# A change to a kernel

A Trainium2 kernel in raw Bass. Each change is traced through the code before it is run; then its result is given, and at the end why.

## The kernel

This version passes the check below. Parts that the changes do not touch are left out, as marked.

~~~python
from contextlib import ExitStack
import numpy as np
import concourse.bass as bass
from concourse import mybir
F32 = mybir.dt.float32
BF16 = mybir.dt.bfloat16
ACT = mybir.ActivationFunctionType
ALU = mybir.AluOpType
ds = bass.ds
P = 128
CM = 64
ROWS = 8
HALF = ROWS // 2
BANK = 512
CREDIT = 3
# ... lines 16 to 18 left out
TAPS = [(0, 0), (0, -1), (0, 1), (-1, 0), (1, 0), (-1, -1), (-1, 1), (1, -1), (1, 1)]
TERM_TAPS = (1, 2)
VECTOR_TAPS = (3, 4, 5, 6)
CHAIN = 1 + len(TERM_TAPS) + len(VECTOR_TAPS)
# ... lines 23 to 30 left out
def pipelined(eng, count, stages):
    deepest = max(lag for lag, _ in stages)
    def step(t, parity, whole):
        for lag, stage in stages:
            if whole or 0 <= t - lag < count:
                stage(t - lag, (parity - lag) % 2)
    start = min(deepest + 1, count)
    pairs = (count - 1 - start) // 2
    for t in range(start):
        step(t, t % 2, False)
    if pairs >= 2:
        with eng.Fori(0, pairs, 1) as k:
            for u in range(2):
                step(2 * k + (start + u), (start + u) % 2, True)
        start += 2 * pairs
    for t in range(start, count + deepest):
        step(t, t % 2, False)
def build(nc, t, out):
    B, _, S, _ = t["x"].shape
    NB = S // ROWS
    N = S * S
    BLK = ROWS * S
    HC = HALF * S
    SP = S + 2
    NT = BLK // P
    REGION = max(SP * SP, 25 * BLK // 2)
# ... lines 57 to 63 stand in the diff
        return i * (NB * each) + (b * each + step)
    def landed(i, b, p):
        return i * (8 * NB) + (b * 8 + (16 - 8 * p))
    ctx = ExitStack()
    with ctx:
        def sb(name, shape, dt=F32):
            return ctx.enter_context(nc.sbuf_tensor(name, shape, dt))
        def sem(name):
            return ctx.enter_context(nc.semaphore(name))
# ... lines 73 to 78 stand in the diff
        def padded(k):
            return R[k][:, 0:SP * SP].rearrange("p (h w) -> p h w", w=SP)
        def flat(k, b):
            return R[k][:, ds(BLK * b, BLK)]
# ... lines 83 to 89 stand in the diff
            return R[k][:, n * BLK:(n + 1) * BLK]
        def halves(ap):
            return ap.rearrange("p (a c) -> p a c", a=2)
        def by_rows(ap):
            return ap.rearrange("p (a r w) -> p a r w", a=2, w=S)
        names = {}
        def mat(name, cols=P, rows=P, dt=F32):
            names[name] = sb("m_" + name, [rows, cols], dt)
            return names[name]
# ... lines 99 to 106 left out
        same_half = mat("same_half")
        dwl1 = mat("dwl1")
        w_dt = [mat(f"w_dt{n}") for n in range(2)]
        w_B = [mat(f"w_B{n}") for n in range(2)]
        w_C = [mat(f"w_C{n}") for n in range(2)]
# ... lines 112 to 121 stand in the diff
        kv, kv_rot, kmean = mat("kv"), mat("kv_rot"), mat("kmean")
# ... lines 123 to 132 stand in the diff
            at[name] = width
            width += groups[name] if name in groups else 1
        host_width = at[CHIP_COLS[0]]
        cols = sb("cols", [P, width])
        def col(name, n=0, rows=slice(0, P)):
            return cols[rows, at[name] + n:at[name] + n + 1]
        def tap_weight(conv, tap):
            return col("taps", 9 * convs.index(conv) + tap_column(tap))
# ... lines 141 to 152 stand in the diff
            block_signals.append((s, owner))
            return s
        setup_loaded = sem("setup_loaded")
        late_loaded = sem("late_loaded")
        setup_vec = sem("setup_vec")
        setup_act = sem("setup_act")
        setup_pe = sem("setup_pe")
        ready = sem("ready")
# ... lines 161 to 172 left out
        b_act = signal("b_act", "a")
        c_sets = []
# ... lines 175 to 186 left out
        d_norm = signal("d_norm", "v")
        d_gate = signal("d_gate", "g")
# ... lines 189 to 195 stand in the diff
        e2_conv = signal("e2_conv", "p")
        e2_sum = signal("e2_sum", "v")
# ... lines 198 to 220 left out
        f2_log = signal("f2_log", "a")
        f2_z = signal("f2_z", "a")
# ... lines 223 to 230 stand in the diff
        f2_out = signal("f2_out", "p")
# ... lines 232 to 238 stand in the diff
        g_fc2 = signal("g_fc2", "p")
        g_x3 = signal("g_x3", "v")
# ... lines 241 to 252 left out
        borders = sem("borders")
        term_done = {n: sem(f"term_done{n}") for n in TERM_TAPS}
        tap_done = [sem(f"tap_done{n}") for n in range(CHAIN)]
# ... lines 256 to 265 left out
        def all_done(eng, i, *signals):
            eng.wait_ge(ready, 1)
            for s in signals:
                k = 4 if s is g_fc1 or s is g_gelu else 1
                eng.wait_ge(s, i * (NB * k) + (NB + CREDIT) * k)
# ... lines 271 to 276 left out
        xp_r = R[1][0:RANK, 0:4 * P]
        dt_r = R[1][0:RANK, 512:512 + 4 * P]
        bc_r = R[1][0:2, 1024:1024 + 4 * P]
        half_ones = R[1][0:2, 1536:1664]
        ones_row = R[1][0:1, 1664:1792]
# ... lines 282 to 287 stand in the diff
        loads = [
            (ident[:, :], t["c_ident"]), (cen128[:, :], t["c_cen128"]), (avg128[:, :], t["c_avg128"]),
# ... lines 290 to 302 left out
        for conv in shifted:
            for q in range(4):
                c0 = at["taps"] + 9 * convs.index(conv) + 6 * (q % 2)
# ... lines 306 to 312 left out
        for sweep in range(2):
# ... lines 314 to 320 left out
        def by_row(ap):
            return ap.rearrange("p (r w) -> p r w", w=S)
        def is_first(b):
            return isinstance(b, int) and b == 0
        def following(b):
            return b if isinstance(b, int) and b == NB - 1 else b + 1
# ... lines 327 to 342 left out
        def shifted_rows(p):
            return work[:, 6 * BLK + p * REP:6 * BLK + (p + 1) * REP]
# ... lines 345 to 357 left out
        def sweep_block(sweep, b):
            return b if sweep == 0 else b * (-1) + (NB - 1)
        block = ctx.enter_context(nc.Block())
        @block.sync
        def _(sp):
# ... lines 363 to 369 left out
            sp.wait_ge(ready, 1)
            with sp.Fori(0, B, 1) as i:
                def load_x(b, p):
                    sp.wait_ge(l0_high, done(i, b - 2))
                    sp.dma_start(x_tile[p], t["x"][ds(i, 1), :, ds(ROWS * b, ROWS), :]
                                 .rearrange("a c h w -> (a c) (h w)")).then_inc(x_in[p], 16)
                def load_tok_table(b, p):
                    sp.wait_ge(f1_kc, done(i, b - 2))
# ... lines 378 to 395 stand in the diff
                    sp.dma_start(R[3][:, 2 * p * BLK:(2 * p + 2) * BLK],
                                 t["tab_ch"][ds(b, 1), :, :].rearrange("a p n -> (a p) n")).then_inc(f2_tab[p], 16)
                def store(b, p):
                    sp.wait_ge(h_scale, done(i, b))
                    sp.dma_start(out[ds(i, 1), :, ds(ROWS * b, ROWS), :].rearrange("a c h w -> (a c) (h w)"),
# ... lines 401 to 406 stand in the diff
                    load_shifted(b, b)
                all_done(sp, i, f1_kv)
                for b in range(2):
                    load_ch_table(b, b)
                pipelined(sp, NB - 2, [(0, lambda b, p: load_ch_table(b + 2, p)), (0, lambda b, p: load_shifted(b + 2, p))])
                pipelined(sp, NB, [(0, store)])
            for p in range(2):
                sp.wait_ge(h_store[p], 16 + B * NB // 2 * 16)
        @block.gpsimd
        def _(g):
            credit(g, "g")
            g.wait_ge(ready, 1)
            with g.Fori(0, B, 1) as i:
# ... lines 420 to 427 left out
                def first_sum(b, p):
# ... lines 429 to 431 left out
                    g.tensor_tensor(tile(4 + p), tile(p), tile(2 + p), ALU.add).then_inc(b_taps[0], 1)
                pipelined(g, NB, [(1, first_sum)])
                for sweep in range(2):
# ... lines 435 to 441 stand in the diff
                        y = flat(3, sweep_block(sweep, b))
                        g.wait_ge(c["hc"], done(i, b))
                        g.tensor_tensor(y, y, tile(4 + p), ALU.add).then_inc(c["y"], 1)
                    if sweep == 0:
# ... lines 446 to 448 left out
                def gate(b, p):
                    z = flat(1, b)[0:CM]
                    g.wait_ge(d_norm, done(i, b))
                    g.tensor_tensor(z, tile(2 + p)[0:CM], z, ALU.mult).then_inc(d_gate, 1)
# ... lines 453 to 470 stand in the diff
                    if isinstance(b, int) and b == 0:
                        g.tensor_copy(region_tile(3, 10), tile(p)).then_inc(f1_ksum, 1)
                    else:
                        g.wait_ge(f1_ksum, done(i, b - 1))
                        g.tensor_tensor(region_tile(3, 10), region_tile(3, 10), tile(p), ALU.add).then_inc(f1_ksum, 1)
# ... lines 476 to 486 left out
                taps = [add_term("cpe2", tap) for tap in TERM_TAPS]
# ... lines 488 to 492 left out
        def _(a):
# ... lines 494 to 503 left out
            with a.Fori(0, B, 1) as i:
# ... lines 505 to 513 left out
                def silu_z(b, p):
                    a.wait_ge(a_mm, done(i, b))
                    a.activation(pad_rows(3, b, slice(CM, P), up=1), rows_of(pair(3))[CM:P], ACT.Identity,
                                 bias=col("xc_b", rows=slice(CM, P)))
# ... lines 518 to 520 left out
                def silu_u(b, p):
# ... lines 522 to 524 left out
                    a.activation(turned.rearrange("p (a r) w -> p a r w", a=2), rows_of(pair(2 * p))[CM:P], ACT.Silu,
                                 bias=col("l1_cb", rows=slice(CM, P))).then_inc(b_act, 1)
# ... lines 527 to 535 left out
                for sweep in range(2):
                    c = c_sets[sweep]
                    def soft(b, p):
# ... lines 539 to 541 left out
                        if sweep == 1 and is_first(b):
                            a.wait_ge(c_sets[0]["du"], done(i, NB - 1))
# ... lines 544 to 552 stand in the diff
                        a.wait_ge(c["step"], done(i, b))
                        a.wait_ge(c["hc" if sweep == 0 else "y"], done(i, b - 2))
                        a.activation(tile(4 + p), tile(p), ACT.Exp, scale=col(f"l1_A{sweep}")).then_inc(c["decay"], 1)
# ... lines 556 to 561 left out
                def squares(b, p):
# ... lines 563 to 565 left out
                def root(b, p):
# ... lines 567 to 573 left out
                def first_tap(conv, k, tile_of, free):
                    def stage(b, p):
                        free(b)
                        a.activation(by_row(tile_of(p)), prow(k, b), ACT.Identity, scale=tap_weight(conv, TAPS[0]),
                                     bias=col(conv + "_b")).then_inc(tap_done[0], 1)
# ... lines 579 to 585 stand in the diff
                def term(conv, n, k, used):
                    def stage(b, p):
# ... lines 588 to 594 stand in the diff
                def squares(b, p):
                    a.wait_ge(e1["yc"], done(i, b))
                    a.wait_ge(e1["tn"], done(i, b - 2))
                    a.activation(halves(tile(2 + p)), pair(2 + 2 * p), ACT.Square).then_inc(e1["sq"], 1)
                def root(b, p):
                    a.wait_ge(e1["var"], done(i, b))
# ... lines 601 to 617 stand in the diff
                    a.activation(by_row(region_tile(3, p)), prow(0, b), ACT.Copy).then_inc(f1_stage, 1)
                def key_exp(b, p):
# ... lines 620 to 641 left out
                def lepe_centre(b, p):
                    a.wait_ge(f2_lepe, done(i, b - 2))
                    a.activation(by_row(tile(4 + p)), prow(0, b), ACT.Identity, scale=tap_weight("lepe", TAPS[0]),
                                 bias=col("lepe_b")).then_inc(f2_centre, 1)
# ... lines 646 to 657 left out
                    def stage(b, p):
                        a.wait_ge(g_fc1, steps(i, b, 4, 4 * CREDIT + j + 1))
                        a.activation(halves(tile(4 + j)), pair(0), ACT.Gelu, bias=col("fc1_o", j)).then_inc(g_gelu, 1)
# ... lines 661 to 675 left out
        def _(pe):
# ... lines 677 to 692 left out
            for j in range(4):
                last = pe.matmul(psum[:, 3, 4 + j:5 + j], raw_fc1[:, P * j:P * (j + 1)], col("n2_b"), start=True, stop=True)
            last.then_inc(setup_pe, 1)
            pe.wait_ge(ready, 1)
            def product(bank, terms):
                for s in range(2):
                    for n, (weights, moving) in enumerate(terms):
                        last = pe.matmul(psum[:, bank + s, 0:HC], weights[:, :], moving(s),
                                         start=(n == 0), stop=(n == len(terms) - 1))
                return last
            def flat_rows(k, b):
                return lambda s: R[k][:, ds(BLK * b + HC * s, HC)]
            def image_rows(k, b, dh=0, dw=0):
# ... lines 706 to 713 stand in the diff
                    pe.wait_ge(l0_relu, done(i, b - 1))
                    product(0, [(ph_a, lambda s: high[p][:, 1 + HALF * s:1 + HALF * (s + 1), :]),
# ... lines 716 to 718 left out
                def xz(b, p):
# ... lines 720 to 723 left out
                    product(5, [(w_z, image_rows(0, b))]).then_inc(a_mm, 1)
                pipelined(pe, NB, [(3, xz), (0, l0)])
                def l1_conv(b, p):
                    pe.wait_ge(b_act, done(i, b - 2))
                    pe.wait_ge(b_taps[3], done(i, b))
                    product(2 * p, [(dwl1, image_rows(3, b, *scan_tap(5))), (same_half, static(tile(6 + p)))])\
                        .then_inc(b_mm, 1)
                pipelined(pe, NB, [(3, l1_conv)])
# ... lines 732 to 749 stand in the diff
                    pe.wait_ge(d_turned, done(i, b))
                    product(2 * p, [(cen64, static(tile(4 + p)))]).then_inc(d_yc, 1)
                def var(b, p):
                    pe.wait_ge(d_sq, done(i, b))
                    pe.wait_ge(d_log, done(i, b - 1))
                    product(4, [(avg128, static(tile(p)))]).then_inc(d_var, 1)
                def l1_out(b, p):
                    pe.wait_ge(d_gate, done(i, b))
                    pe.wait_ge(d_out, done(i, b - 1))
                    product(6, [(w_l1out, flat_rows(1, b))]).then_inc(d_mm, 1)
# ... lines 760 to 767 stand in the diff
                    product(2 + 2 * p, [(cen128, image_rows(1, b))]).then_inc(e1["yc"], 1)
                def var(b, p):
                    pe.wait_ge(e1["sq"], done(i, b))
                    pe.wait_ge(e1["log"], done(i, b - 1))
                    product(6, [(avg128, static(tile(2 + p)))]).then_inc(e1["var"], 1)
                all_done(pe, i, d_norm)
                pipelined(pe, NB, [(3, centre), (4, var), (1, convolve)])
                def in_act(b, p):
                    pe.wait_ge(e2_ti, done(i, b - 1))
                    pe.wait_ge(e2_act, done(i, b - 1))
# ... lines 778 to 788 stand in the diff
                    pe.wait_ge(f1_bias, done(i, b - 2))
                    pe.wait_ge(f1_vT, done(i, b - 2))
                    for n in range(NT):
                        tokens = region_tile(3, p)[:, P * n:P * (n + 1)]
                        pe.matmul(kin[:, n, 0:P], tokens, w_k[:, :], start=True, stop=True)
                        last = pe.transpose(kin[:, n, P:2 * P], tokens, ident[:, :])
                    last.then_inc(f1_mm, 1)
                def kv_sum(b, p):
# ... lines 797 to 799 left out
                    for n in range(NT):
                        first = isinstance(b, int) and b == 0 and n == 0
                        final = isinstance(b, int) and b == NB - 1 and n == NT - 1
                        last = pe.matmul(psum[:, 6, 0:2 * P], tile(4 + p)[:, P * n:P * (n + 1)], kcs(p)[:, n, :],
# ... lines 804 to 807 left out
                acc = region_tile(3, 8)
# ... lines 809 to 813 left out
                for n in range(NT):
                    last = pe.matmul(psum[:, 6, 300:301], region_tile(3, 10)[:, P * n:P * (n + 1)], col("one"),
# ... lines 816 to 830 left out
                def attend(b, p):
# ... lines 832 to 834 left out
                    for s in range(2):
                        pe.matmul(psum[:, 4 + s, 0:HC], kv[:, :], static(region_tile(3, 4 + p))(s), start=True, stop=False)
                        last = pe.matmul(psum[:, 4 + s, 0:HC], kv_rot[:, :], static(region_tile(3, 6 + p))(s), start=False,
                                         stop=False)
# ... lines 839 to 853 stand in the diff
                    product(6, [(w_out, static(tile(2 + p)))]).then_inc(f2_out, 1)
                pipelined(pe, NB, [(0, query), (1, denominator), (2, attend), (3, project), (2, convolve)])
                def g_centre(b, p):
                    pe.wait_ge(g_t, done(i, b))
                    pe.wait_ge(g_tn, done(i, b - 1))
                    product(2, [(cen128, flat_rows(3, b))]).then_inc(g_yc, 1)
# ... lines 860 to 863 left out
                def up(j):
                    def stage(b, p):
                        if j == 0:
                            pe.wait_ge(g_tn, done(i, b))
                        pe.wait_ge(g_gelu, steps(i, b, 4, 4 * CREDIT + j))
                        product(0, [(fc1[:, P * j:P * (j + 1)], flat_rows(2, b))]).then_inc(g_fc1, 1)
                    return stage
                def down(j):
                    def stage(b, p):
                        if j == 0:
                            pe.wait_ge(g_x3, done(i, b - 1))
                        pe.wait_ge(g_gelu, steps(i, b, 4, 4 * CREDIT + j + 1))
                        for s in range(2):
                            last = pe.matmul(psum[:, 4 + s, 0:HC], fc2[:, P * j:P * (j + 1)], static(tile(4 + j))(s),
                                             start=(j == 0), stop=(j == 3))
                        if j == 3:
                            last.then_inc(g_fc2, 1)
# ... lines 881 to 896 left out
        def _(v):
# ... lines 898 to 967 left out
            with v.Fori(0, B, 1) as i:
# ... lines 969 to 1008 left out
                def scan_tap_stage(n):
                    def stage(b, p):
                        sofar = by_row(tile(4 + p))
                        v.wait_ge(b_taps[n - 2], done(i, b))
                        if n == 4:
                            v.wait_ge(b_mm, done(i, b - 2))
                        v.scalar_tensor_tensor(out=by_row(tile(6 + p)) if n == 4 else sofar,
                                               in0=prow(3, b, *scan_tap(n)), scalar=col("l1taps", n), in1=sofar,
                                               op0=ALU.mult, op1=ALU.add).then_inc(b_taps[n - 1], 1)
                    return stage
                pipelined(v, NB, [(2, scan_tap_stage(n)) for n in (2, 3, 4)])
                for sweep in range(2):
                    c = c_sets[sweep]
                    edge = BLK - 1 if sweep == 0 else 0
# ... lines 1023 to 1040 stand in the diff
                        v.wait_ge(c["C"], done(i, b))
                        y = flat(3, b) if sweep == 0 else tile(4 + p)
                        v.tensor_tensor(halves(y), halves(tile(6 + p)), pair(6), ALU.mult).then_inc(c["hc"], 1)
                    pipelined(v, NB, [(3, input_term), (3, scan), (3, outputs), (1, step_size)])
                def rows(b, p):
                    v.wait_ge(d_yc, done(i, b - 2))
                    v.scalar_tensor_tensor(out=tile(4 + p)[0:CM], in0=flat(2, b)[0:CM], scalar=col("Dsum", rows=slice(0, CM)),
                                           in1=flat(3, b)[0:CM], op0=ALU.mult, op1=ALU.add).then_inc(d_rows, 1)
                def normalise(b, p):
# ... lines 1050 to 1052 left out
                def residual(b, p):
                    v.wait_ge(d_mm, done(i, b))
                    for s in range(2):
                        x = prow(0, b, rows=HALF, skip=HALF * s)
                        last = v.scalar_tensor_tensor(out=x, in0=pair(6)[:, s].rearrange("p (r w) -> p r w", w=S),
                                                      scalar=col("cv2_b"), in1=x, op0=ALU.add, op1=ALU.add)
                    last.then_inc(d_out, 1)
# ... lines 1060 to 1087 stand in the diff
                    v.wait_ge(f1_ksum, done(i, b - 2))
                    v.wait_ge(f1_ks, done(i, b - 2))
                    v.tensor_tensor(by_tile(tile(p)), token_psum(p)[:, :, 0:P],
                                    kbias[:, :].unsqueeze(1).broadcast_to((P, NT, P)), ALU.add).then_inc(f1_bias, 1)
# ... lines 1092 to 1108 left out
                v.tensor_copy(region_tile(3, 8)[:, 0:2 * P], psum[:, 6, 0:2 * P]).then_inc(kv_vec, 1)
                v.wait_ge(kv_pe, i * 3 + 1)
                v.tensor_copy(region_tile(3, 9)[:, 0:2 * P], psum[:, 7, 0:2 * P])
                v.tensor_scalar(kmean[:, :], headmask[:, :], psum[:, 6, 300:301], 1.0 / N, ALU.mult, ALU.mult)\
                    .then_inc(kv_vec, 1)
                v.wait_ge(kv_pe, i * 3 + 2)
                v.scalar_tensor_tensor(out=kv[:, :], in0=psum[:, 0, 0:P], scalar=1.0 / N, in1=headmask[:, :],
# ... lines 1116 to 1130 stand in the diff
                def query_phi(b, p):
                    v.wait_ge(f2_exp, done(i, b))
                    v.wait_ge(f2_qs, done(i, b - 2))
                    v.scalar_tensor_tensor(out=halves(tile(p)), in0=pair(0), scalar=col("q_b1"),
                                           in1=halves(region_tile(3, 8 + p)), op0=ALU.add, op1=ALU.max).then_inc(f2_phi, 1)
                def weigh(b, p):
                    v.wait_ge(f2_z, done(i, b))
                    v.tensor_tensor(halves(tile(p)), halves(tile(p)), pair(2), ALU.mult).then_inc(f2_phiz, 1)
                def residual2(b, p):
                    v.wait_ge(f2_out, done(i, b))
                    for s in range(2):
                        x = prow(1, b, rows=HALF, skip=HALF * s)
# ... lines 1143 to 1153 stand in the diff
                    v.wait_ge(g_tap7, done(i, b))
                    v.scalar_tensor_tensor(out=by_row(flat(3, b)), in0=prow(1, b, *TAPS[8]),
                                           scalar=tap_weight("cpe2", TAPS[8]), in1=by_row(chain_tile("cpe2", 2, p)),
                                           op0=ALU.mult, op1=ALU.add).then_inc(g_t, 1)
                def g_normalise(b, p):
                    v.wait_ge(g_rstd, done(i, b))
                    v.tensor_tensor(halves(flat(2, b)), halves(tile(2 + p)), pair(2), ALU.mult).then_inc(g_tn, 1)
# ... lines 1161 to 1164 left out
                taps = [chain_tap(v, i, "cpe2", tap, 1, lambda p: chain_tile("cpe2", 2, p)) for tap in VECTOR_TAPS]
                pipelined(v, NB, [(1, taps[0]), (1, taps[1]), (5, x3), (1, taps[2]), (1, taps[3]), (1, tap_7), (1, tap_8),
                                  (3, g_normalise)])
def constants(S):
# ... lines 1169 to 1176 left out
    half = np.zeros((2, P), f)
# ... lines 1178 to 1241 left out
~~~

## The check

Each version is built for the chip and then run in the instruction-level simulator with its race detector on. The run must end, and the outputs must be finite and agree with the reference within bounds. A version can fail by a data race, a semaphore race, a deadlock, NaN or inf, wrong values, a read of memory that it has not written, or a refusal by the build. The simulator fills memory that was never written with NaN and refuses most reads of bytes that still belong to an earlier tile.

## Change 1, to the kernel above

~~~diff
--- before.py
+++ after.py
@@ -57,7 +57,7 @@
     QUARTER = BLK // 4
     GROUP = HALF * SP
     REP = 4 * GROUP
-    scratch = nc.dram_tensor("scratch", [P, SP * SP], F32).ap()
+    scratch = {c: nc.dram_tensor("scratch_" + c, [P, SP * SP], F32).ap() for c in ("cpe1", "dwc", "lepe")}
     def done(i, b):
         return i * NB + (b + (1 + CREDIT))
     def steps(i, b, each, step):
@@ -73,6 +73,7 @@
         psum = ctx.enter_context(nc.psum_tensor("psum", [P, 8, BANK], F32))
         def pair(bank):
             return psum[:, bank:bank + 2, 0:HC]
+        bu_flat = psum[:, 4:6, :].rearrange("p a c -> p (a c)")[:, 0:BLK]
         def rows_of(ap):
             return ap.rearrange("p a (r w) -> p a r w", w=S)
         R = [sb(f"region{k}", [P, REGION]) for k in range(4)]
@@ -83,7 +84,6 @@
         def prow(k, b, dh=0, dw=0, rows=ROWS, skip=0):
             return padded(k)[:, ds(ROWS * b + (1 + dh + skip), rows), 1 + dw:1 + dw + S]
         work = sb("work", [P, 6 * BLK + 2 * REP])
-        relu_tiles = work[:, 8 * BLK:10 * BLK]
         def tile(n):
             return work[:, n * BLK:(n + 1) * BLK]
         def region_tile(k, n):
@@ -112,10 +112,8 @@
         cen64 = mat("cen64")
         w_l1out = mat("w_l1out")
         convs = ("cpe1", "dwc", "lepe", "cpe2")
-        diag = {c: [mat(f"{c}_{n}") for n in range(9 - CHAIN)] for c in convs if c != "lepe"}
-        shift_mask = mat("shift_mask", 32)
-        reptaps = {"lepe": mat("lepe_reptaps", 12)}
-        shifted = {"lepe": mat("lepe_shifted", 3 * P)}
+        diag = {c: [mat(f"{c}_{n}") for n in range(9 - CHAIN)] for c in convs if c == "cpe2"}
+        shifted = {c: mat(c + "_shifted", 3 * P) for c in convs[:3]}
         w_in, w_act, w_q, w_out = mat("w_in"), mat("w_act"), mat("w_q"), mat("w_out")
         w_k = mat("w_k")
         kbias = mat("kbias")
@@ -123,10 +121,12 @@
         fc1 = mat("fc1", 4 * P)
         fc2 = mat("fc2", 4 * P)
         w3 = mat("w3", 9 * P, dt=BF16)
-        def tapped(i, conv, b):
-            return i * (3 * NB) + (b + (("cpe1", "dwc", "cpe2").index(conv) * NB + 1 + CREDIT))
-        def termed(i, conv, b):
-            return i * (3 * NB) + (b + (("cpe1", "dwc", "cpe2").index(conv) * NB + 1))
+        def tapped(i, b):
+            return i * NB + (b + (1 + CREDIT))
+        def sided(i, conv, b, taps):
+            return i * (6 * NB) + (b * 2 + (convs.index(conv) * 2 * NB + taps))
+        def termed(i, b):
+            return i * NB + (b + 1)
         groups = {"fc1_b": 4, "taps": 36, "l1taps": 6, "l1_D": 4, "fc1_o": 4}
         at, width = {}, 0
         for name in HOST_COLS + CHIP_COLS:
@@ -141,12 +141,12 @@
         def chain_tap(eng, i, conv, n, k, tile_of):
             def stage(b, p):
                 tgt = by_row(tile_of(p))
-                eng.wait_ge(tap_done[n - 1], tapped(i, conv, b))
+                eng.wait_ge(tap_done[n - 1], tapped(i, b))
                 eng.scalar_tensor_tensor(out=tgt, in0=prow(k, b, *TAPS[n]), scalar=tap_weight(conv, TAPS[n]), in1=tgt,
                                          op0=ALU.mult, op1=ALU.add).then_inc(tap_done[n], 1)
             return stage
         def chain_tile(conv, n, p):
-            return region_tile(0, 2 * n + p) if conv == "cpe2" else tile((0, 4, 6)[n] + p)
+            return region_tile(0, 2 * n + p)
         block_signals = []
         def signal(name, owner):
             s = sem(name)
@@ -189,7 +189,8 @@
         d_mm = signal("d_mm", "p")
         d_out = signal("d_out", "v")
         e1 = {k: signal(f"e1_{k}", o) for k, o in (
-            ("conv", "p"), ("t", "v"), ("yc", "p"), ("sq", "a"), ("var", "p"), ("log", "a"), ("rstd", "a"), ("tn", "v"))}
+            ("centre", "a"), ("conv", "p"), ("t", "v"), ("yc", "p"), ("sq", "a"), ("var", "p"), ("log", "a"), ("rstd", "a"), ("tn", "v"))}
+        e2_centre = signal("e2_centre", "a")
         e2_mm = signal("e2_mm", "p")
         e2_ti = signal("e2_ti", "v")
         e2_act = signal("e2_act", "a")
@@ -223,8 +224,6 @@
         f2_num = signal("f2_num", "p")
         f2_phiz = signal("f2_phiz", "v")
         f2_centre = signal("f2_centre", "a")
-        f2_left = signal("f2_left", "v")
-        f2_right = signal("f2_right", "v")
         f2_conv = signal("f2_conv", "p")
         f2_lepe = signal("f2_lepe", "v")
         f2_ta = signal("f2_ta", "g")
@@ -232,7 +231,12 @@
         f2_t2 = signal("f2_t2", "v")
         f2_tab = [sem(f"f2_tab{n}") for n in range(2)]
         v_stored = sem("v_stored")
-        f2_shift_begun = sem("f2_shift_begun")
+        x_stored = [sem(f"x_stored{n}") for n in range(2)]
+        x_shifted = [sem(f"x_shifted{n}") for n in range(2)]
+        ti_stored = [sem(f"ti_stored{n}") for n in range(2)]
+        ti_shifted = [sem(f"ti_shifted{n}") for n in range(2)]
+        shift_begun = sem("shift_begun")
+        side_taps = sem("side_taps")
         v_shifted = [sem(f"v_shifted{n}") for n in range(2)]
         g_fc1 = signal("g_fc1", "p")
         g_gelu = signal("g_gelu", "a")
@@ -282,6 +286,8 @@
         kb_row = R[1][0:1, 1792:1920]
         w3_nat = R[2][:, 0:9 * P]
         w3_T = R[2][:, 9 * P:18 * P]
+        reptaps = {c: R[3][:, 12 * n:12 * n + 12] for n, c in enumerate(shifted)}
+        shift_mask = R[3][:, 64:96]
         raw_in = R[3][:, 128:256]
         raw_act = R[3][:, 256:384]
         raw_fc1 = R[3][:, 384:896]
@@ -378,18 +384,43 @@
                     sp.wait_ge(f1_ks, done(i, b - 2))
                     sp.dma_start(region_tile(3, 6 + p), t["tab_tok"][ds(b, 1), :, :].rearrange("a p n -> (a p) n"))\
                         .then_inc(f1_tab[p], 16)
+                def stored_rows(b):
+                    return ds(ROWS * SP * b, (ROWS + 2 if isinstance(b, int) and b == NB - 1 else ROWS) * SP)
+                def fetch_shifted(conv, b, p, landed_sem):
+                    for q in range(4):
+                        rows = scratch[conv][:, ds(ROWS * SP * b + 2 * SP * q, GROUP)]
+                        sp.dma_start(shifted_rows(p)[32 * q:32 * q + 32, :].rearrange("c (j x) -> c j x", j=4),
+                                     rows.rearrange("(j c) x -> c j x", j=4)).then_inc(landed_sem, 16)
+                def store_x(b, p):
+                    sp.wait_ge(d_out, done(i, b))
+                    sp.dma_start(scratch["cpe1"][:, stored_rows(b)], R[0][:, stored_rows(b)]).then_inc(x_stored[p], 16)
+                def load_x_shifted(b, p):
+                    sp.wait_ge(e1["conv"], done(i, b - 2))
+                    sp.wait_ge(x_stored[p], landed(i, b, p))
+                    if following(b) is not b:
+                        sp.wait_ge(x_stored[1 - p], landed(i, b + 1, 1 - p))
+                    fetch_shifted("cpe1", b, p, x_shifted[p])
+                def store_ti(b, p):
+                    if is_first(b):
+                        sp.wait_ge(borders, i * 5 + 3)
+                    sp.wait_ge(e2_ti, done(i, b))
+                    sp.dma_start(scratch["dwc"][:, stored_rows(b)], R[3][:, stored_rows(b)]).then_inc(ti_stored[p], 16)
+                def load_ti_shifted(b, p):
+                    sp.wait_ge(e1["conv"], done(i, NB - 1))
+                    sp.wait_ge(e2_conv, done(i, b - 2))
+                    sp.wait_ge(ti_stored[p], landed(i, b, p))
+                    if following(b) is not b:
+                        sp.wait_ge(ti_stored[1 - p], landed(i, b + 1, 1 - p))
+                    fetch_shifted("dwc", b, p, ti_shifted[p])
                 def store_v(b, p):
-                    rows = ds(ROWS * SP * b, (ROWS + 2 if isinstance(b, int) and b == NB - 1 else ROWS) * SP)
                     sp.wait_ge(e2_v, done(i, b))
-                    sp.dma_start(scratch[:, rows], R[0][:, rows]).then_inc(v_stored, 16)
+                    sp.dma_start(scratch["lepe"][:, stored_rows(b)], R[0][:, stored_rows(b)]).then_inc(v_stored, 16)
                 def load_shifted(b, p):
+                    sp.wait_ge(e2_conv, done(i, NB - 1))
                     sp.wait_ge(f2_conv, done(i, b - 2))
                     if is_first(b):
                         sp.wait_ge(v_stored, i * (16 * NB) + 16 * NB)
-                    for q in range(4):
-                        rows = scratch[:, ds(ROWS * SP * b + 2 * SP * q, GROUP)]
-                        sp.dma_start(shifted_rows(p)[32 * q:32 * q + 32, :].rearrange("c (j x) -> c j x", j=4),
-                                     rows.rearrange("(j c) x -> c j x", j=4)).then_inc(v_shifted[p], 16)
+                    fetch_shifted("lepe", b, p, v_shifted[p])
                 def load_ch_table(b, p):
                     sp.wait_ge(f2_qc, done(i, b - 2))
                     sp.wait_ge(f2_qs, done(i, b - 2))
@@ -401,6 +432,8 @@
                                  tile(p)).then_inc(h_store[p], 16)
                 all_done(sp, i - 1, *G_ALL)
                 pipelined(sp, NB, [(0, load_x)])
+                pipelined(sp, NB, [(0, store_x), (3, load_x_shifted)])
+                pipelined(sp, NB, [(0, store_ti), (2, load_ti_shifted)])
                 pipelined(sp, NB, [(0, store_v)])
                 pipelined(sp, NB, [(0, load_tok_table)])
                 for b in range(2):
@@ -435,7 +468,7 @@
                     c = c_sets[sweep]
                     def du(b, p):
                         g.wait_ge(c["step"], done(i, b))
-                        g.wait_ge(c["h"], done(i, b - 2))
+                        g.wait_ge(c["bu"], done(i, b - 2))
                         g.tensor_tensor(tile(2 + p), tile(p), flat(2, sweep_block(sweep, b)), ALU.mult)\
                             .then_inc(c["du"], 1)
                     def add_y(b, p):
@@ -453,18 +486,14 @@
                 pipelined(g, NB, [(0, gate)])
                 def add_term(conv, n):
                     def stage(b, p):
-                        g.wait_ge(term_done[n], termed(i, conv, b))
-                        g.wait_ge(tap_done[n - 1], tapped(i, conv, b))
+                        g.wait_ge(term_done[n], termed(i, b))
+                        g.wait_ge(tap_done[n - 1], tapped(i, b))
                         g.tensor_tensor(chain_tile(conv, n, p), chain_tile(conv, n - 1, p), chain_tile(conv, n, p),
                                         ALU.add).then_inc(tap_done[n], 1)
                     return stage
-                taps = [add_term("cpe1", tap) for tap in TERM_TAPS]
-                pipelined(g, NB, [(0, tap) for tap in taps])
                 all_done(g, i, d_mm)
                 clear_frame(padded(3))
                 clear_frame(padded(1))
-                taps = [add_term("dwc", tap) for tap in TERM_TAPS]
-                pipelined(g, NB, [(3, tap) for tap in taps])
                 def ksum(b, p):
                     g.wait_ge(ready, 1)
                     g.wait_ge(f1_k, done(i, b))
@@ -544,9 +573,7 @@
                         a.activation(halves(tile(p)), pair(2 * p), ACT.Abs, bias=col(f"l1_dtb{sweep}")).then_inc(c["abs"], 1)
                         a.wait_ge(c["abs"], done(i, b))
                         a.activation(tile(p), tile(p), ACT.Exp, scale=-1.0).then_inc(c["exp"], 1)
-                        a.wait_ge(c["step"], done(i, b - 2))
-                        a.activation(halves(relu_tiles[:, BLK * p:BLK * (p + 1)]), pair(2 * p), ACT.Relu,
-                                     bias=col(f"l1_dtb{sweep}")).then_inc(c["relu"], 1)
+                        a.activation(pair(2 * p), pair(2 * p), ACT.Relu, bias=col(f"l1_dtb{sweep}")).then_inc(c["relu"], 1)
                         a.wait_ge(c["exp"], done(i, b))
                         a.activation(tile(p), tile(p), ACT.Ln, bias=col("one")).then_inc(c["log"], 1)
                     def decay(b, p):
@@ -579,7 +606,7 @@
                     return stage
                 def terms(conv, k, lag, rows, used):
                     def free(b):
-                        a.wait_ge(tap_done[1], tapped(i, conv, b - 2))
+                        a.wait_ge(tap_done[1], tapped(i, b - 2))
                         a.wait_ge(rows, done(i, following(b)))
                     return [(lag, first_tap(conv, k, lambda p: chain_tile(conv, 0, p), free))] +\
                         [(lag, term(conv, n, k, used)) for n in TERM_TAPS]
@@ -588,7 +615,7 @@
                         if n == TERM_TAPS[-1]:
                             a.wait_ge(used, done(i, b - 2))
                         else:
-                            a.wait_ge(tap_done[n + 1], tapped(i, conv, b - 2))
+                            a.wait_ge(tap_done[n + 1], tapped(i, b - 2))
                         a.activation(by_row(chain_tile(conv, n, p)), prow(k, b, *TAPS[n]), ACT.Copy,
                                      scale=tap_weight(conv, TAPS[n])).then_inc(term_done[n], 1)
                     return stage
@@ -601,17 +628,27 @@
                     a.activation(halves(tile(2 + p)), pair(6), ACT.Ln, bias=col("eps")).then_inc(e1["log"], 1)
                     a.wait_ge(e1["log"], done(i, b))
                     a.activation(tile(2 + p), tile(2 + p), ACT.Exp, scale=-0.5).then_inc(e1["rstd"], 1)
+                def cpe1_centre(b, p):
+                    a.wait_ge(d_out, done(i, b))
+                    a.wait_ge(e1["t"], done(i, b - 2))
+                    a.activation(by_row(tile(p)), prow(0, b), ACT.Identity, scale=tap_weight("cpe1", TAPS[0]),
+                                 bias=col("cpe1_b")).then_inc(e1["centre"], 1)
                 all_done(a, i, d_gate)
                 a.preload_act_table_set("natural_log_exp_and_others")
-                pipelined(a, NB, terms("cpe1", 0, 0, d_out, e1["t"]) + [(3, squares), (4, root)])
+                pipelined(a, NB, [(0, cpe1_centre), (3, squares), (4, root)])
                 def silu_act(b, p):
                     a.wait_ge(e2_mm, done(i, b))
                     a.activation(halves(flat(2, b)), pair(2), ACT.Silu, bias=col("act_o")).then_inc(e2_act, 1)
                 def silu_v(b, p):
                     a.wait_ge(e2_sum, done(i, b))
                     a.activation(prow(0, b), by_row(tile(2 + p)), ACT.Silu).then_inc(e2_v, 1)
+                def dwc_centre(b, p):
+                    a.wait_ge(e2_ti, done(i, b))
+                    a.wait_ge(e2_sum, done(i, b - 2))
+                    a.activation(by_row(tile(p)), prow(3, b), ACT.Identity, scale=tap_weight("dwc", TAPS[0]),
+                                 bias=col("dwc_b")).then_inc(e2_centre, 1)
                 a.wait_ge(borders, i * 5 + 3)
-                pipelined(a, NB, terms("dwc", 3, 3, e2_ti, e2_sum) + [(5, silu_v), (0, silu_act)])
+                pipelined(a, NB, [(0, silu_act), (5, dwc_centre), (7, silu_v)])
                 def stage(b, p):
                     a.wait_ge(e2_v, done(i, b))
                     a.wait_ge(f1_mm, done(i, b - 2))
@@ -706,8 +743,15 @@
                 return lambda s: prow(k, b, dh, dw, rows=HALF, skip=HALF * s)
             def static(ap):
                 return lambda s: ap[:, HC * s:HC * (s + 1)]
-            def taps(conv, k, b):
-                return [(d, image_rows(k, b, *tap)) for d, tap in zip(diag[conv], TAPS[CHAIN:])]
+            def shifted_taps(conv, bank, p, fresh):
+                rows = shifted_rows(p).rearrange("p (j r w) -> p j r w", j=4, w=SP)
+                for dw in range(3):
+                    for j in range(4):
+                        for s in range(2):
+                            c0, half = P * dw + 32 * j, slice(CM * s, CM * s + CM)
+                            last = pe.matmul(psum[32 * j:32 * j + 32, bank + s, 0:HC], shifted[conv][half, c0:c0 + 32],
+                                             rows[half, j, :, dw:dw + S], start=(fresh and dw == 0), stop=(dw == 2))
+                return last
             with pe.Fori(0, B, 1) as i:
                 def l0(b, p):
                     pe.wait_ge(l0_high, done(i, b))
@@ -732,18 +776,21 @@
                 for sweep in range(2):
                     c = c_sets[sweep]
                     def dt(b, p):
-                        pe.wait_ge(c["relu"], done(i, b - 2))
+                        pe.wait_ge(c["step"], done(i, b - 2))
                         product(2 * p, [(w_dt[sweep], flat_rows(2, sweep_block(sweep, b)))]).then_inc(c["dt"], 1)
                     def bc(b, p):
                         if sweep == 1 and is_first(b):
-                            pe.wait_ge(c_sets[0]["bu"], done(i, NB - 1))
+                            pe.wait_ge(c_sets[0]["h"], done(i, NB - 1))
                             pe.wait_ge(c_sets[0]["hc"], done(i, NB - 1))
-                        pe.wait_ge(c["bu"], done(i, b - 1))
-                        product(4, [(w_B[sweep], flat_rows(2, sweep_block(sweep, b)))]).then_inc(c["B"], 1)
+                        pe.wait_ge(c["h"], done(i, b - 1))
+                        whole = flat(2, sweep_block(sweep, b))
+                        pe.matmul(bu_flat[:, 0:BANK], w_B[sweep][:, :], whole[:, 0:BANK], start=True, stop=True)
+                        pe.matmul(bu_flat[:, BANK:BLK], w_B[sweep][:, :], whole[:, BANK:BLK], start=True, stop=True)\
+                            .then_inc(c["B"], 1)
                         pe.wait_ge(c["hc"], done(i, b - 1))
                         product(6, [(w_C[sweep], flat_rows(2, sweep_block(sweep, b)))]).then_inc(c["C"], 1)
-                    all_done(pe, i, b_act if sweep == 0 else c_sets[0]["relu"])
-                    pipelined(pe, NB, [(0, dt), (3, bc)])
+                    all_done(pe, i, b_act if sweep == 0 else c_sets[0]["step"])
+                    pipelined(pe, NB, [(3, bc), (0, dt)])
                 def yc(b, p):
                     pe.wait_ge(d_norm, done(i, b - 2))
                     pe.wait_ge(d_rows, done(i, b))
@@ -760,8 +807,9 @@
                 pipelined(pe, NB, [(4, l1_out), (2, var), (1, yc)])
                 def convolve(b, p):
                     pe.wait_ge(e1["t"], done(i, b - 1))
-                    pe.wait_ge(d_out, done(i, following(b)))
-                    product(0, taps("cpe1", 0, b)).then_inc(e1["conv"], 1)
+                    pe.wait_ge(x_shifted[p], i * (32 * NB) + (b * 32 + (64 - 32 * p)))
+                    pe.sem_inc(shift_begun, 1)
+                    shifted_taps("cpe1", 0, p, True).then_inc(e1["conv"], 1)
                 def centre(b, p):
                     pe.wait_ge(e1["t"], done(i, b))
                     pe.wait_ge(e1["tn"], done(i, b - 2))
@@ -778,11 +826,12 @@
                     product(0, [(w_in, flat_rows(2, b))])
                     product(2, [(w_act, flat_rows(2, b))]).then_inc(e2_mm, 1)
                 def dwc(b, p):
-                    pe.wait_ge(e2_ti, done(i, following(b)))
+                    pe.wait_ge(ti_shifted[p], i * (32 * NB) + (b * 32 + (64 - 32 * p)))
                     pe.wait_ge(e2_sum, done(i, b - 2))
-                    product(4 + 2 * p, taps("dwc", 3, b)).then_inc(e2_conv, 1)
+                    pe.sem_inc(shift_begun, 1)
+                    shifted_taps("dwc", 4 + 2 * p, p, True).then_inc(e2_conv, 1)
                 all_done(pe, i, e1["tn"])
-                pipelined(pe, NB, [(4, dwc), (0, in_act)])
+                pipelined(pe, NB, [(0, in_act), (6, dwc)])
                 def keys(b, p):
                     kin = token_psum(p)
                     pe.wait_ge(f1_stage, done(i, b))
@@ -839,15 +888,8 @@
                     last.then_inc(f2_num, 1)
                 def convolve(b, p):
                     pe.wait_ge(v_shifted[p], i * (32 * NB) + (b * 32 + (64 - 32 * p)))
-                    pe.sem_inc(f2_shift_begun, 1)
-                    rows = shifted_rows(p).rearrange("p (j r w) -> p j r w", j=4, w=SP)
-                    for dw in range(3):
-                        for j in range(4):
-                            for s in range(2):
-                                c0, half = P * dw + 32 * j, slice(CM * s, CM * s + CM)
-                                last = pe.matmul(psum[32 * j:32 * j + 32, 4 + s, 0:HC], shifted["lepe"][half, c0:c0 + 32],
-                                                 rows[half, j, :, dw:dw + S], start=False, stop=(dw == 2))
-                    last.then_inc(f2_conv, 1)
+                    pe.sem_inc(shift_begun, 1)
+                    shifted_taps("lepe", 4, p, False).then_inc(f2_conv, 1)
                 def project(b, p):
                     pe.wait_ge(f2_ta, done(i, b))
                     pe.wait_ge(f2_t2, done(i, b - 1))
@@ -1023,18 +1065,18 @@
                     def step_size(b, p):
                         v.wait_ge(c["log"], done(i, b))
                         v.wait_ge(c["relu"], done(i, b))
-                        v.tensor_tensor(tile(p), tile(p), relu_tiles[:, BLK * p:BLK * (p + 1)], ALU.add).then_inc(c["step"], 1)
+                        v.tensor_tensor(halves(tile(p)), halves(tile(p)), pair(2 * p), ALU.add).then_inc(c["step"], 1)
                     def input_term(b, p):
                         v.wait_ge(c["du"], done(i, b))
                         v.wait_ge(c["B"], done(i, b))
-                        v.tensor_tensor(halves(tile(2 + p)), halves(tile(2 + p)), pair(4), ALU.mult).then_inc(c["bu"], 1)
+                        v.tensor_tensor(bu_flat, tile(2 + p), bu_flat, ALU.mult).then_inc(c["bu"], 1)
                     def scan(b, p):
                         v.wait_ge(c["bu"], done(i, b))
                         v.wait_ge(c["decay"], done(i, b))
                         first = isinstance(b, int) and b == 0
                         start = col("zero") if first else tile(7 - p)[:, edge:edge + 1]
                         way = (lambda ap: ap) if sweep == 0 else (lambda ap: ap[:, ::-1])
-                        v.tensor_tensor_scan(way(tile(6 + p)), way(tile(4 + p)), way(tile(2 + p)), initial=start,
+                        v.tensor_tensor_scan(way(tile(6 + p)), way(tile(4 + p)), way(bu_flat), initial=start,
                                              op0=ALU.mult, op1=ALU.add).then_inc(c["h"], 1)
                     def outputs(b, p):
                         v.wait_ge(c["h"], done(i, b))
@@ -1060,28 +1102,40 @@
                 all_done(v, i, c_sets[1]["y"])
                 pipelined(v, NB, [(5, residual), (3, normalise), (0, rows)])
                 def add_taps(b, p):
-                    v.wait_ge(tap_done[-1], tapped(i, "cpe1", b))
+                    v.wait_ge(side_taps, sided(i, "cpe1", b, 2))
                     v.wait_ge(e1["conv"], done(i, b))
-                    v.tensor_tensor(prow(1, b).rearrange("p (a r) w -> p a r w", a=2), by_rows(chain_tile("cpe1", 2, p)),
+                    v.tensor_tensor(prow(1, b).rearrange("p (a r) w -> p a r w", a=2), by_rows(tile(p)),
                                     rows_of(pair(0)), ALU.add).then_inc(e1["t"], 1)
                 def normalise(b, p):
                     v.wait_ge(e1["rstd"], done(i, b))
                     v.tensor_tensor(halves(flat(2, b)), halves(tile(2 + p)), pair(2 + 2 * p), ALU.mult)\
                         .then_inc(e1["tn"], 1)
-                taps = [chain_tap(v, i, "cpe1", tap, 0, lambda p: chain_tile("cpe1", 2, p)) for tap in VECTOR_TAPS]
-                pipelined(v, NB, [(5, normalise), (2, add_taps)] + [(1, tap) for tap in taps])
+                def side_tap(conv, k, acc, n, centre):
+                    def stage(b, p):
+                        if n == 1:
+                            v.wait_ge(centre, done(i, b))
+                        else:
+                            v.wait_ge(side_taps, sided(i, conv, b, 1))
+                        v.scalar_tensor_tensor(out=by_row(tile(acc + p)), in0=prow(k, b, *TAPS[n]),
+                                               scalar=tap_weight(conv, TAPS[n]), in1=by_row(tile(acc + p)),
+                                               op0=ALU.mult, op1=ALU.add).then_inc(side_taps, 1)
+                    return stage
+                left = side_tap("cpe1", 0, 0, 1, e1["centre"])
+                right = side_tap("cpe1", 0, 0, 2, e1["centre"])
+                pipelined(v, NB, [(5, normalise), (2, add_taps), (1, left), (1, right)])
                 def ti(b, p):
                     v.wait_ge(e2_mm, done(i, b))
                     v.tensor_scalar(prow(3, b).rearrange("p (a r) w -> p a r w", a=2), rows_of(pair(0)), col("in_o"),
                                     None, ALU.add).then_inc(e2_ti, 1)
                 def add_taps(b, p):
-                    v.wait_ge(tap_done[-1], tapped(i, "dwc", b))
+                    v.wait_ge(side_taps, sided(i, "dwc", b, 2))
                     v.wait_ge(e2_conv, done(i, b))
                     v.wait_ge(e2_v, done(i, b - 2))
-                    v.tensor_tensor(halves(tile(2 + p)), halves(chain_tile("dwc", 2, p)), pair(4 + 2 * p), ALU.add)\
+                    v.tensor_tensor(halves(tile(2 + p)), halves(tile(p)), pair(4 + 2 * p), ALU.add)\
                         .then_inc(e2_sum, 1)
-                taps = [chain_tap(v, i, "dwc", tap, 3, lambda p: chain_tile("dwc", 2, p)) for tap in VECTOR_TAPS]
-                pipelined(v, NB, [(1, ti), (4, taps[0]), (5, add_taps), (4, taps[1]), (4, taps[2]), (4, taps[3])])
+                left = side_tap("dwc", 3, 0, 1, e2_centre)
+                right = side_tap("dwc", 3, 0, 2, e2_centre)
+                pipelined(v, NB, [(6, left), (6, right), (0, ti), (6, add_taps)])
                 def key_in(b, p):
                     v.wait_ge(f1_mm, done(i, b))
                     v.wait_ge(f1_kc, done(i, b - 2))
@@ -1116,15 +1170,8 @@
                                        op0=ALU.mult, op1=ALU.mult).then_inc(kv_vec, 1)
                 v.wait_ge(kv_pe, i * 3 + 3)
                 v.tensor_copy(kv_rot[:, :], psum[:, 1, 0:P]).then_inc(kv_vec, 1)
-                def lepe_side(n, before, after):
-                    def stage(b, p):
-                        acc = by_row(tile(4 + p))
-                        v.wait_ge(before, done(i, b))
-                        v.scalar_tensor_tensor(out=acc, in0=prow(0, b, *TAPS[n]), scalar=tap_weight("lepe", TAPS[n]),
-                                               in1=acc, op0=ALU.mult, op1=ALU.add).then_inc(after, 1)
-                    return stage
                 def add_taps(b, p):
-                    v.wait_ge(f2_right, done(i, b))
+                    v.wait_ge(side_taps, sided(i, "lepe", b, 2))
                     v.wait_ge(f2_conv, done(i, b))
                     v.wait_ge(f2_out, done(i, b - 2))
                     v.tensor_tensor(halves(tile(2 + p)), halves(tile(4 + p)), pair(4), ALU.add).then_inc(f2_lepe, 1)
@@ -1143,11 +1190,12 @@
                         last = v.scalar_tensor_tensor(out=x, in0=pair(6)[:, s].rearrange("p (r w) -> p r w", w=S),
                                                       scalar=col("out_b"), in1=x, op0=ALU.add, op1=ALU.add)
                     last.then_inc(f2_t2, 1)
-                left, right = lepe_side(1, f2_centre, f2_left), lepe_side(2, f2_left, f2_right)
+                left = side_tap("lepe", 0, 4, 1, f2_centre)
+                right = side_tap("lepe", 0, 4, 2, f2_centre)
                 pipelined(v, NB, [(2, left), (2, right), (0, query_phi), (1, weigh), (3, residual2), (2, add_taps)])
                 def tap_7(b, p):
                     acc = by_row(chain_tile("cpe2", 2, p))
-                    v.wait_ge(tap_done[-1], tapped(i, "cpe2", b))
+                    v.wait_ge(tap_done[-1], tapped(i, b))
                     v.scalar_tensor_tensor(out=acc, in0=prow(1, b, *TAPS[7]), scalar=tap_weight("cpe2", TAPS[7]), in1=acc,
                                            op0=ALU.mult, op1=ALU.add).then_inc(g_tap7, 1)
                 def tap_8(b, p):
~~~

### Trace

1. The hunks in order.
   - `scratch` becomes three DRAM tensors.
   - `bu_flat` is a flat view of PSUM banks 4 and 5. `relu_tiles` goes.
   - `diag` shrinks to cpe2, `shifted` grows to three matrices, and `reptaps` and `shift_mask` move into `R[3]`.
   - `tapped` and `termed` lose `conv`; `sided` is added; `chain_tile` is region 0 only.
   - New semaphores: `e1["centre"]`, `e2_centre`, `x_stored[2]`, `x_shifted[2]`, `ti_stored[2]`, `ti_shifted[2]`, `shift_begun`, `side_taps`.
   - SP gains `store_x`, `load_x_shifted`, `store_ti`, `load_ti_shifted`.
   - GpSimd drops the cpe1 and dwc adds; `du` waits on `bu`.
   - ScalarE writes Relu into `pair(2 * p)` and gains two centres.
   - TensorE gets `shifted_taps`, a `bc` over `bu_flat`, and new waits and lags.
   - VectorE reads relu from PSUM, scans from `bu_flat`, and has `side_tap` stages.

2. Shapes. The slice `whole[:, BANK:BLK]` needs BLK between 513 and 1024. S is not printed. With S=96, BLK=768, HC=384, NB=12, SP=98, GROUP=392 and REP=1568. The two `bc` matmuls are then 512 and 256 columns, each within one bank. The old `relu_tiles` end, 10*768=7680, fits `work` at 7744, which agrees. S=96 is used as the example below.

3. Space. Four diag matrices (2048 B), `shift_mask` and `reptaps` (176 B) go; two `shifted` matrices of 1536 B come. Growth is 848 B. Mats stand in omitted lines, so a total cannot be formed.

4. Setup scratch. `reptaps` takes `R[3]` columns 0 to 35 and `shift_mask` 64 to 95, both below `raw_in` at 128, so they do not overlap. The lines that load and read them are left out, so nothing is concluded beyond the disjoint ranges.

5. Scan phase. Does in-place Relu clobber a bank still in use? `dt` for b waits `c["step"], done(i, b - 2)`, and `step_size` is the last reader of `pair(2 * p)`. It waits `c["relu"]`. Abs precedes Relu on ScalarE, with the wait for `c["abs"], done(i, b)` between them. `input_term` has one SBUF and one PSUM input. The scan has SBUF decay and PSUM `bu_flat`, so at most one tensor is from PSUM. `bc` waits `c["h"], done(i, b - 1)`, which closes reuse of banks 4 and 5. `tile(2 + p)` is last read by `input_term`, and `du` waits `c["bu"]` at b-2. Closed. For sweep 1, `bc` waits sweep 0's final `h` and `hc`, and `all_done` covers `step`.

6. `shifted_taps`. Output group j lands on PSUM partitions 32j to 32j+31, bank `bank + s`. K is 64 rows starting at 64s. The two row halves write different banks, so the row-tile collision does not arise. `start` holds only at dw=0, once per quadrant and bank; the Trainium skill's PSUM page gives one clear per bank and quadrant, so other groups keep their bits. With q=2s the rows are 4s to 4s+3 (dh=-1), with q=2s+1 they start two rows lower (dh=+1). Centre, left and right supply dh=0. All nine taps are present.

7. `side_taps`. Per image there are 3 convs × 2 × NB increments = 6*NB. For cpe1 b=0 the left tap makes 1, right waits 1 and makes 2, and `add_taps` waits 2. For dwc b=0 the base is 24, with waits at 25 and 26. VectorE is the only incrementer and waits each value in turn. Closed.

8. `x_shifted`. Each fetch is four DMAs of 16, so 64. b=0: 64; b=1, p=1: 32+32=64; b=2: 128. Per image 6*64=384=32*NB. `load_x_shifted` for b+2 waits `e1["conv"], done(i, b)`, whose matmuls follow TensorE's wait for b. So only one fetch group per parity is in flight. Closed. `ti_shifted` is closed likewise by `e2_conv`.

9. Landing area. `shifted_rows(0)` is `work` 4608 to 6175, overlapping tiles 6 and 7. The first load follows `d_out`, after the scan phase on VectorE (`all_done(v, i, c_sets[1]["y"])`). Closed.

10. `x_stored`. Does each wait pin one store? The schedule is `[(0, store_x), (3, load_x_shifted)]`. Steps by hand:
    - t=0: store 0 on `x_stored[0]`.
    - t=1: store 1 on `x_stored[1]`.
    - t=2: store 2 on `x_stored[0]`.
    - t=3: store 3 on `x_stored[1]`, then load 0 waits `x_stored[0]` ≥ 0+16 = 16 and `x_stored[1]` ≥ 8+16-8 = 16.

    Between store 0 and store 2 SP waits only `d_out`. `residual` on VectorE waits `d_mm`, and nothing in that chain reads `x_stored`. Stores 0 and 2 can therefore both be in flight on one semaphore while the wait for 16 is pending.

11. Can the queue's order close step 10? The Trainium skill's DMA page says a DMA's 16 is made of increments by engines finishing independently, that completion is not FIFO per issuing engine, and that two DMAs in flight on one semaphore let a wait for the earlier be met by the later one's counts. Some engines of store 2 can fill in for engines of store 0 still writing. Nothing closes this.

12. A middle trip: t=7 issues store 7, then load 4 waits `x_stored[0]` ≥ 4*8+16 = 48 (stores 0, 2, 4), while store 6 was issued at t=6. Load 3 at t=6 waited store 4 through its `1 - p` wait, but only after store 6 was issued in that same step. Same fault. At the tail, load 11 waits `x_stored[1]` ≥ 88+8=96, the full total, which is sound. By then the earlier waits have been passed.

13. `ti_stored`. The schedule is `[(0, store_ti), (2, load_ti_shifted)]`. At t=2, store 2 on `ti_stored[0]` is issued before load 0 waits that semaphore for 16. The previous step held no load. Same fault. By contrast `v_stored` is waited only at the image total, 16*NB.

14. Deadlock. Store 3 precedes load 0 on SP, but every `residual` finishes without any shifted load. For dwc, TensorE runs `in_act` six blocks ahead of `dwc`; load 0 needs only ti 2. `ti` on VectorE needs `e2_mm` only, and `left` for b comes at step b+6, when ScalarE's centre for b (step b+5) needs only products already reachable. No cycle is seen.

15. Frame of `R[3]`. `store_ti` waits `borders` at i*5+3 for block 0, and ScalarE waits the same before its dwc centres. VectorE's left tap waits `e2_centre`. The increments stand in omitted lines, but the value is the one already awaited there.

16. Weighing. The met fault is the `x_stored` wait for 16 at load 0, in every image, with stores 0 and 2 unordered on one semaphore; `ti_stored` repeats it later. The possible stale read of `scratch_cpe1` follows from the same wait, so the semaphore race is met first. The remaining doubt is whether the detector counts two DMAs of one SP queue as unordered. The forecast is a semaphore race.

Verdict before the run: it fails with a semaphore race (chance of passing: 27 in 100).

### Result

The version failed with a semaphore race.

~~~text
SemaphoreRace: SP (I-217) waits for semaphore $213 x_stored0 >= 16, which can be met by SP (I-198) (incremented it to 16) and also by SP (I-206) (incremented it to 32): on hardware the wait may pass after either.
~~~

## Trying a fix

Step 10 found it: I-217 is load 0's wait for `x_stored0 >= 16`; I-198 (to 16) and I-206 (to 32) are stores 0 and 2. One cure is to await each store before the next on its semaphore. Load lag 1 supplies that, also for step 13's `ti_stored`.

~~~diff
--- before.py
+++ after.py
@@ -433,6 +433,6 @@
                 all_done(sp, i - 1, *G_ALL)
                 pipelined(sp, NB, [(0, load_x)])
-                pipelined(sp, NB, [(0, store_x), (3, load_x_shifted)])
-                pipelined(sp, NB, [(0, store_ti), (2, load_ti_shifted)])
+                pipelined(sp, NB, [(0, store_x), (1, load_x_shifted)])
+                pipelined(sp, NB, [(0, store_ti), (1, load_ti_shifted)])
                 pipelined(sp, NB, [(0, store_v)])
                 pipelined(sp, NB, [(0, load_tok_table)])
~~~

Load b now waits for stores b and b+1 before store b+2 is issued, so each semaphore has one store in flight. Counts and space stay. SP meets the `e1["conv"]` and `e2_conv` waits for b-2 earlier, but those convolutions need only loads already issued, so no cycle arises. A second fault hidden in the new PSUM scan, the frame reads or the row-tiled matmuls remains possible, though the trace finds none. Chance of passing: 77 in 100.

The patched version passed the check.

The run confirms the forecast and shows the race gone; the patched version was not run on a chip. The patch cures the fault: both stores that a load names land before their semaphores are used again. It gives up the head start of stores b+2 and b+3 over load b, and of store b+2 in the `ti` pipeline. The forecast's "waits for stores b and b+1" leaves out load NB-1, which waits for its own store. No run tested the `ti_stored` hunk alone.

## Why change 1 failed

The deciding rule is on the Trainium skill's DMA page: a DMA's 16 is counted by engines that finish independently, so two DMAs in flight on one semaphore can fill each other's count. Before the change the only `scratch` stores were those of `store_v`, and their one wait was for the image total, which no subset can meet.

The result on a chip could be wrong: the fetch may read rows of `scratch["cpe1"]` that store 0 has not finished writing (not run).

The trace in hindsight. The forecast was right. Step 10 decided it, by listing stores 0 to 3 ahead of load 0, and step 11 supplied the rule. The 848 B growth, the `x_shifted` values 64, 64, 128, the 48 at load 4 and the 96 at load 11 all recount. The result settles step 16's doubt for this wait: the checker does treat the increments of stores 0 and 2, both on the SP queue, as unordered. Step 13 applied the same reasoning to `ti_stored`, whose lag the patched version also shortens; no run reported that race. Step 2's S=96 is a guess from unprinted shapes, and steps 4 and 15 touch left-out lines; none carries the finding.

To carry over. When several DMAs share a semaphore and a wait counts only some of them, list which DMAs are already issued at each wait, including the order of stages within one pipeline step. Each DMA that the wait does not count must be ordered after the wait, or after the completion of the DMAs that it does count.
